# A change to a kernel

A Trainium2 kernel in raw Bass. Each change is traced through the code before it is run; then its result is given, and at the end why.

## The inputs

From the reference program:

~~~python
kernel_name = 'mk_lm_tower_d1_tok_ids512_r4_189e75'
~~~

The reference program's inputs, by name, type and shape:

~~~text
x: int32 [128, 128]
L0_tok_weight: float32 [12500, 128]
L0_tok_num_value: int32 [12500]
L0_tok_is_num: bool [12500]
L0_attn_Wq: float32 [128, 512]
L0_attn_Wkv: float32 [128, 1024]
L0_attn_scale: float32 [8]
L0_attn_mix_pre: float32 [8, 8]
L0_attn_mix_post: float32 [8, 8]
L0_attn_Wout: float32 [512, 128]
L0_attn_bout: float32 [128]
L0_ffn_Wr_sp: float32 [128, 8]
L0_ffn_br_sp: float32 [8]
L0_ffn_Wr_fq: float32 [128, 8]
L0_ffn_br_fq: float32 [8]
L0_ffn_Ws1: float32 [128, 512]
L0_ffn_bs1: float32 [512]
L0_ffn_Ws2: float32 [512, 128]
L0_ffn_bs2: float32 [128]
L0_ffn_W1_sp: float32 [8, 128, 512]
L0_ffn_b1_sp: float32 [8, 512]
L0_ffn_W2_sp: float32 [8, 512, 128]
L0_ffn_b2_sp: float32 [8, 128]
L0_ffn_W1_fq: float32 [8, 128, 512]
L0_ffn_b1_fq: float32 [8, 512]
L0_ffn_W2_fq: float32 [8, 512, 128]
L0_ffn_b2_fq: float32 [8, 128]
~~~

## The kernel

This version passes the check below. Parts that the changes do not touch are left out, as marked.

~~~python
from contextlib import ExitStack
import concourse.bass as bass
from concourse import mybir
F32 = mybir.dt.float32
F32R = mybir.dt.float32r
BF16 = mybir.dt.bfloat16
I32 = mybir.dt.int32
U8 = mybir.dt.uint8
ALU = mybir.AluOpType
ACT = mybir.ActivationFunctionType
X_AXIS = mybir.AxisListType.X
P = 128
VOCAB, D = 12500, 128
B, N = 128, 128
TILES = B * N // P
H, DH = 8, 64
HD = H * DH
HC = HD // P
E, FF = 8, 512
FC = FF // P
CAP = 1280
ROWS = E * CAP
BANKS = 2
RE = BANKS * E
# ... lines 25 to 31 left out
DROPPED = 1 << 20
# ... lines 33 to 35 left out
def need(eng, sem, count, most=None):
    if isinstance(count, int):
        if most is not None:
            count = min(count, most)
        if count <= 0:
            return
    eng.wait_ge(sem, count)
def need_apart(eng, sem, count):
    need(eng, sem, count)
    if not isinstance(count, int):
        eng.nop(nofuse=True)
class Chain:
    def __init__(self, eng, sem):
        self.eng, self.sem, self.n, self.at = eng, sem, 0, None
# ... lines 50 to 66 stand in the diff
        _, _, per, before = self.at
        assert self.n - before == per, (self.n - before, per)
        self.n = before + per * rounds
        self.at = None
def pipelined(eng, step, body, first, last, lead, end, chain=None, per=0):
# ... lines 72 to 82 left out
def build(nc, x, weight, num_value, is_num, Wq, Wkv, scale, mix_pre, mix_post, Wout, bout,
# ... lines 84 to 86 left out
    sent = [nc.dram_tensor(f"sent_{b}", (ROWS, D), F32).ap() for b in ("sp", "fq")]
    answered = [nc.dram_tensor(f"answered_{b}", (ROWS, D), F32).ap() for b in ("sp", "fq")]
    with ExitStack() as whole:
        def keep(name, shape, dt=F32):
            return whole.enter_context(nc.sbuf_tensor(name, shape, dt))
        ident = keep("ident", [P, P])
        h_sb = keep("h_sb", [P, TILES * D])
        ids = keep("ids", [P, B], I32)
        slots = keep("slots", [P, TILES * BANKS], I32)
        gates = keep("gates", [P, TILES * BANKS])
# ... lines 97 to 107 left out
        for which, weights in enumerate(((W1_sp, b1_sp, W2_sp, b2_sp), (W1_fq, b1_fq, W2_fq, b2_fq), (Ws1, bs1, Ws2, bs2))):
            feed_forward(nc, which, *weights, bs2, sent, answered, ident, h_sb, slots, gates, norm2, acc,
                         out.rearrange("b n d -> (b n) d"))
def setup(nc, x, weight, num_value, is_num, Wq, Wkv, scale, mix_pre, mix_post, Wout,
# ... lines 112 to 115 left out
    with ExitStack() as s:
        def sb(name, shape, dt=F32):
            return s.enter_context(nc.sbuf_tensor(name, shape, dt))
        def sem(name):
            return s.enter_context(nc.semaphore(name))
# ... lines 121 to 168 left out
        def _(sp):
# ... lines 170 to 187 left out
        def _(pool):
# ... lines 189 to 205 left out
        def _(act):
            for n, (ps, hi) in enumerate(((ps_m, "M_hi"), (ps_n, "N_hi"))):
                act.wait_ge(s_M, n + 1)
                nc.scalar.activation(mats[hi][:, :], ps[:, :], ACT.Copy).then_inc(s_hi, 1)
            with act.Fori(0, chunks // 2) as i:
                for k in range(2):
# ... lines 212 to 214 left out
                    act.dma_start(t_t[:, bass.ds(i * (2 * CH) + k * CH, CH)], rows[k][:, :]).then_inc(s_put[k], 16)
# ... lines 216 to 218 left out
        def _(pe):
# ... lines 220 to 231 left out
            nc.tensor.transpose(ps_c[:, 256:384], idx_f[:, :], ident[:, :]).then_inc(s_coefd, 1)
# ... lines 233 to 241 left out
        def _(dve):
# ... lines 243 to 245 left out
            nc.vector.tensor_scalar(spre[:, :], pre[:, :], sc[:, 0:1], None, ALU.mult).then_inc(s_coef, 1)
# ... lines 247 to 254 left out
            for w, (src, co) in enumerate(((wqT, cpre), (wo, cpost))):
                for c in range(HC):
                    nc.vector.tensor_tensor(mixed[w * HC + c][:, :, :], src[:, c, :].unsqueeze(1).to_broadcast([P, H, D]),
                                            co[:, c, :].unsqueeze(2).to_broadcast([P, H, D]), ALU.mult).then_inc(s_mixed, 1)
# ... lines 259 to 269 left out
            with dve.Fori(0, chunks // 2) as i:
                link.enter(i, 0, per)
                for k in range(2):
# ... lines 273 to 284 left out
                    need_apart(dve, s_sine, 2 * i + (k + 1))
                    nc.vector.copy_predicated(rows[k][:, :].rearrange("p (r d) -> p r d", r=VC),
                                              mask_c[k][:, :].unsqueeze(2).to_broadcast([VP, VC, D]),
                                              sines[k][:, :].rearrange("p (r d) -> p r d", r=VC)).then_inc(s_done, 1)
# ... lines 289 to 296 stand in the diff
        def pb(name, cols):
            return s.enter_context(nc.psum_tensor(name, [P, cols], F32))
        def sem(name):
            return s.enter_context(nc.semaphore(name))
        got = [sb(f"got{k}", [P, D]) for k in range(8)]
        gi = [sb(f"gi{k}", [P, 4], I32) for k in range(2)]
        x1 = [sb(f"x1_{k}", [P, 2 * D]) for k in range(2)]
        xT_hi = sb("xT_hi", [P, 4, 2 * N], F32R)
        xT_lo = sb("xT_lo", [P, 4, 2 * N], F32R)
# ... lines 306 to 308 left out
        expd = [sb(f"expd{k}", [P, H * N]) for k in range(2)]
        total = [sb(f"total{k}", [P, H]) for k in range(4)]
        rtotal = [sb(f"rtotal{k}", [P, H]) for k in range(2)]
        prob = [sb(f"prob{k}", [P, H * N]) for k in range(2)]
# ... lines 313 to 319 stand in the diff
        mv2 = [sb(f"mv2_{k}", [P, 4, 2]) for k in range(2)]
        var = sb("var", [P, 8])
        rstd = [sb(f"rstd{k}", [P, 8]) for k in range(2)]
        power = sb("power", [P, 8])
        wr = sb("wr", [P, RE])
        br_b = sb("br_b", [P, RE])
        tri = sb("tri", [P, P], BF16)
# ... lines 327 to 347 stand in the diff
        ps_x = pb("ps_x", 512)
        ps_o = pb("ps_o", 512)
        names = ("scored", "copied", "maxed", "expd", "rtot", "normed", "turned", "turn_out", "u_made", "u_out",
                 "pv", "h1", "w_made", "w_hi", "w_lo", "x_made", "x_turned", "xhi", "xlo", "stat1", "stat2",
                 "rstd", "x2", "x2_turned", "x2T", "logit", "logit_out", "chosen", "cum", "cum_out", "routed",
                 "gate_in", "gate_exp", "resid", "const", "cload", "chain", "pchain")
        S = {n: sem("a_" + n) for n in names}
        s_got = [sem(f"a_got{k}") for k in range(8)]
        s_sent = [sem(f"a_sent{k}") for k in range(8)]
        block = s.enter_context(nc.Block())
        def live(i, k):
            return not isinstance(i, int) or 0 <= BODY * i + k < TILES
        def tile(i, k):
            return i * BODY + k
        def group(i, k):
# ... lines 363 to 368 stand in the diff
            sp.dma_start(wr[:, E:RE], Wr_fq).then_inc(S["cload"], 16)
            sp.dma_start(br_b[:, 0:E], br_sp.rearrange("(o e) -> o e", o=1).to_broadcast([P, E])).then_inc(S["cload"], 16)
            sp.dma_start(br_b[:, E:RE], br_fq.rearrange("(o e) -> o e", o=1).to_broadcast([P, E])).then_inc(S["cload"], 16)
            sp.dma_start(bout_b[:, :], bout.rearrange("(o e) -> o e", o=1).to_broadcast([P, D])).then_inc(S["cload"], 16)
        @block.gpsimd
        def _(pool):
            link = Chain(pool, S["pchain"])
            link.inc(nc.gpsimd.memset(power[:, :], -0.5))
# ... lines 377 to 383 stand in the diff
            link(nc.gpsimd.affine_select(out=tri[:, :], in_=tri[:, :], compare_op=ALU.is_ge, fill=0.0,
                                         base=0, pattern=[[1, P]], channel_multiplier=-1))
            pool.wait_ge(S["cload"], 80)
            nc.gpsimd.memset(var[:, :], 1.0).then_inc(S["const"], 1)
# ... lines 388 to 399 stand in the diff
                    nc.gpsimd.indirect_dma_start(
# ... lines 401 to 415 stand in the diff
                    if live(i, k + 4):
                        need(pool, S["stat1"], quad(i, k + 4) + 1)
                    if live(i, k - 8):
                        need(pool, S["stat2"], quad(i, k - 8) + 1)
                    need(pool, S["x_made"], group(i, k), GROUPS)
                    need(pool, S["x2"], group(i, k - 12), GROUPS)
                    if not isinstance(i, int):
                        pool.nop(nofuse=True)
                    m1, m2 = mv1[(k // 4 + 1) % 2], mv2[(k // 4) % 2]
# ... lines 425 to 460 stand in the diff
                    need(pe, S["w_lo"], group(i, k) * 4 + 4)
                    cols = slice(b * N, (b + 1) * N)
                    hi, lo = xT_hi[:, m % 4, cols], xT_lo[:, m % 4, cols]
                    for n, (lhs, rhs) in enumerate(((hi, w_hi), (hi, w_lo), (lo, w_hi))):
                        r = rhs[m % 2][:, b, :, :].rearrange("p g j -> p (g j)")
                        for half in range(2):
                            mm = nc.tensor.matmul(ps_s[:, half * 512:(half + 1) * 512], lhs,
                                                  r[:, half * 512:(half + 1) * 512], start=(n == 0), stop=(n == 2))
                    mm.then_inc(S["scored"], 1)
                if live(i, k - 3):
                    need(pe, S["normed"], tile(i, k - 2))
                    need(pe, S["u_out"], tile(i, k - 3))
# ... lines 473 to 478 stand in the diff
                    for q in (2 * (k % 2), 2 * (k % 2) + 1):
                        need(pe, S["w_lo"], group(i, 2 * m) * 4 + q - 1)
                        for g in (2 * q, 2 * q + 1):
                            o = ps_w[q % 2][:, (g % 2) * 256:(g % 2 + 1) * 256]
# ... lines 483 to 485 left out
                            mm = nc.tensor.matmul(o, M_hi, xT_lo[:, m % 4, :], start=False, stop=True)
                        mm.then_inc(S["w_made"], 1)
                if live(i, k - 4):
                    need(pe, S["turn_out"], tile(i, k - 3))
                    need(pe, S["u_out"], tile(i, k - 3))
# ... lines 491 to 498 stand in the diff
                    mm.then_inc(S["pv"], 1)
                if live(i, k - 3):
                    m, b = (k - 3) // 2, (k - 3) % 2
                    need(pe, S["turn_out"], tile(i, k - 2))
                    cols = slice(b * N, (b + 1) * N)
                    hi, lo = xT_hi[:, m % 4, cols], xT_lo[:, m % 4, cols]
                    for n, (lhs, rhs) in enumerate(((hi, "N_hi"), (hi, "N_lo"), (lo, "N_hi"))):
                        for half in range(2):
# ... lines 507 to 525 stand in the diff
        def _(act):
            def step(i, k):
                j = k % 4
                def exps(heads):
                    for g in heads:
                        ins = nc.scalar.activation(expd[(k - 1) % 2][:, g * N:(g + 1) * N],
                                                   masked[(k - 1) % 2][:, g * N:(g + 1) * N], ACT.Exp,
# ... lines 533 to 552 stand in the diff
                    exps(range(0, 3))
                if live(i, k - 3):
                    need(act, S["turned"], tile(i, k - 2))
                    need(act, S["pv"], tile(i, k - 4))
                    nc.scalar.activation(probT[(k - 3) % 2][:, :], ps_ut[:, :], ACT.Copy).then_inc(S["turn_out"], 1)
                if live(i, 2 * (k // 2 + 1)):
                    m = k // 2 + 1
                    for q in (2 * (k % 2), 2 * (k % 2) + 1):
                        need(act, S["w_made"], group(i, 2 * m) * 4 + q + 1)
                        need(act, S["scored"], tile(i, 2 * m) - 2)
# ... lines 563 to 572 stand in the diff
        def _(dve):
            link = Chain(dve, S["chain"])
            dve.wait_ge(S["const"], 1)
            link(nc.vector.tensor_copy(rank[:, :], rank_i[:, :]))
# ... lines 577 to 649 stand in the diff
                        need(dve, S["w_hi"], group(i, 2 * m) * 4 + q + 1)
# ... lines 651 to 667 stand in the diff
                        n2 = norm2[:, bass.ds(tile(i, k - 10) * 2, 8)].rearrange("p (t c) -> p t c", c=2)
# ... lines 669 to 704 stand in the diff
    routed = which < 2
    name = ("sp", "fq", "sh")[which]
    G = 2 * P
    EACH = ROWS // E // G if routed else B * N // G
    GROUPS = EACH * E if routed else EACH
    BODY, FIRST, LAST = (2 * EACH, 1, GROUPS // (2 * EACH) - 1) if routed else (4, 1, GROUPS // 4 - 1)
    RING = EACH if routed else 2
    LOADS = 64
    with ExitStack() as s:
        def sb(n, shape, dt=F32):
            return s.enter_context(nc.sbuf_tensor(f"{name}_{n}", shape, dt))
        def sem(n):
            return s.enter_context(nc.semaphore(f"{name}_{n}"))
# ... lines 718 to 724 left out
        xT_hi = [sb(f"xT_hi{k}", [P, G], F32R) for k in range(2)]
        xT_lo = [sb(f"xT_lo{k}", [P, G], F32R) for k in range(2)]
# ... lines 727 to 731 left out
        ps_x = [s.enter_context(nc.psum_tensor(f"{name}_ps_x{k}", [P, 512], F32)) for k in range(2)]
        ps_h = [s.enter_context(nc.psum_tensor(f"{name}_ps_h{k}", [P, FC, G], F32)) for k in range(2)]
        ps_o = [s.enter_context(nc.psum_tensor(f"{name}_ps_o{k}", [P, 512], F32)) for k in range(2)]
        S = {n: sem(n) for n in ("w_hi", "w_lo", "rows", "turned", "xhi", "xlo", "up", "gelu", "down", "part",
                                 "out", "added", "index")}
        s_w = [sem(f"w{k}") for k in range(2)]
        s_in = [sem(f"in{k}") for k in range(RING)] if routed else []
# ... lines 739 to 741 left out
        def live(i, k):
            return not isinstance(i, int) or 0 <= BODY * i + k < GROUPS
        def group(i, k):
            return i * BODY + k
# ... lines 746 to 754 left out
        def tile(i, t):
            return i * (BODY * TILES // GROUPS) + t
# ... lines 757 to 761 left out
        def _(sp):
            if which == 0:
                sp.dma_start(part[0][:, 0, :], bs2.rearrange("(o d) -> o d", o=1).to_broadcast([P, D])).then_inc(S["index"], 16)
            def step(i, k):
# ... lines 766 to 780 left out
                if routed and live(i, k + 4):
                    need(sp, S["turned"], group(i, k + 4) - RING + 1)
                    sp.dma_start(rows[(k + 4) % RING][:, :, :],
                                 dram_rows(sent[which], i, k + 4)).then_inc(s_in[(k + 4) % RING], 16)
# ... lines 785 to 792 left out
        def _(pe):
            def step(i, k):
                if live(i, k + 1):
# ... lines 796 to 801 left out
                    for b in range(2):
                        mm = nc.tensor.transpose(ps_x[c][:, b * P:(b + 1) * P], rows[(k + 1) % RING][:, b, :], ident[:, :])
                    mm.then_inc(S["turned"], 1)
                if live(i, k):
# ... lines 806 to 809 left out
                    for f in range(FC):
# ... lines 811 to 813 left out
                        mm = nc.tensor.matmul(ps_h[c][:, f, :], hi, xT_lo[c][:, :], start=False, stop=True)
                    mm.then_inc(S["up"], 1)
                if live(i, k - 1):
# ... lines 817 to 819 left out
                    for b in range(2):
                        for f in range(FC):
                            mm = nc.tensor.matmul(ps_o[c][:, b * D:(b + 1) * D], hid[c][:, f, b * P:(b + 1) * P],
# ... lines 823 to 826 left out
        def _(act):
            def step(i, k):
# ... lines 829 to 833 left out
                if live(i, k):
# ... lines 835 to 837 left out
                    for f in range(FC):
                        ins = nc.scalar.activation(hid[c][:, f, :], ps_h[c][:, f, :], ACT.Gelu, bias=b1_c[side(k)][:, f:f + 1])
# ... lines 840 to 842 left out
        def _(dve):
            def step(i, k):
                a = k + 2
                if opens(a) and live(i, a):
                    c = side(a)
                    e = expert(i, a)
                    dve.wait_ge(s_w[c], (i + a // EACH // 2 + 1) * LOADS if routed else LOADS)
# ... lines 850 to 852 left out
                    nc.vector.tensor_tensor(w1_lo[c][:, :], w1[c][:, :], w1_hi[c][:, :].bitcast(F32), ALU.subtract).then_inc(S["w_lo"], 1)
                if not routed and live(i, k + 2):
                    need(dve, S["turned"], group(i, k) + 1)
                    for b in range(2):
                        t = tile(i, 2 * (k + 2) + b)
                        ins = nc.vector.tensor_scalar(rows[k % 2][:, b, :], h_sb[:, bass.ds(t * D, D)],
                                                      norm2[:, bass.ds(t * 2, 1)], norm2[:, bass.ds(t * 2 + 1, 1)],
                                                      ALU.subtract, ALU.mult)
                    ins.then_inc(S["rows"], 1)
                if live(i, k + 1):
                    c = (k + 1) % 2
                    need(dve, S["xhi"], group(i, k) + 2)
                    nc.vector.tensor_tensor(xT_lo[c][:, :], ps_x[c][:, 0:G], xT_hi[c][:, :].bitcast(F32), ALU.subtract).then_inc(S["xlo"], 1)
                if which == 1 and live(i, k - 1):
                    for t in gathered(k - 1):
# ... lines 868 to 870 left out
                        nc.vector.scalar_tensor_tensor(a, back[t % 8][:, :], gates[:, bass.ds(n * 2, 1)], a,
                                                       ALU.mult, ALU.add).then_inc(S["added"], 1)
                if live(i, k - 1):
                    c = (k - 1) % 2
                    if which == 2:
                        need(dve, S["out"], group(i, k) - 2)
                        for b in range(2):
# ... lines 878 to 880 left out
                            ins = nc.vector.scalar_tensor_tensor(part[c][:, b, :], back[t % 8][:, :], gates[:, bass.ds(n * 2 + 1, 1)],
                                                                 acc[:, bass.ds(n * D, D)], ALU.mult, ALU.add)
                        ins.then_inc(S["part"], 1)
# ... lines 884 to 890 left out
                    nc.vector.tensor_tensor(res[c][:, :, :], ps_o[c][:, 0:G].rearrange("p (b d) -> p b d", b=2), plus,
                                            ALU.add).then_inc(S["out"], 1)
            pipelined(dve, step, BODY, FIRST, LAST, 4, GROUPS + 2)
        @block.gpsimd
        def _(pool):
            if which == 0:
                pool.wait_ge(S["index"], 16)
                per = TILES // 16
                with pool.Fori(0, 16) as i:
                    at = bass.ds(i * (per * D), per * D)
                    nc.gpsimd.tensor_tensor(acc[:, at].rearrange("p (t d) -> p t d", t=per),
                                            h_sb[:, at].rearrange("p (t d) -> p t d", t=per),
                                            part[0][:, 0, :].unsqueeze(1).to_broadcast([P, per, D]), ALU.add).then_inc(S["added"], 1)
# ... lines 904 to 906 left out
            def step(i, k):
# ... lines 908 to 916 left out
                nc.gpsimd.tensor_copy(back_i[c][:, 0:2 * len(ts)], slots[:, bass.ds(tile(i, ts[0]) * 2, 2 * len(ts))]).then_inc(S["index"], 1)
                need_apart(pool, S["index"], group(i, a) + 1)
                for n, t in enumerate(ts):
                    if which == 1:
                        need_apart(pool, S["added"], tile(i, t) - 7)
                    nc.gpsimd.indirect_dma_start(back[t % 8][:, :], None, answered[bank],
# ... lines 923 to 930 stand in the diff
        "L0_ffn_b1_sp", "L0_ffn_W2_sp", "L0_ffn_b2_sp", "L0_ffn_W1_fq", "L0_ffn_b1_fq", "L0_ffn_W2_fq", "L0_ffn_b2_fq"]
def kernel(**inputs):
    import numpy as np
# ... lines 934 to 945 left out
~~~

## The check

Each version is built for the chip and then run in the instruction-level simulator with its race detector on. The run must end, and the outputs must be finite and agree with the reference within bounds. A version can fail by a data race, a semaphore race, a deadlock, NaN or inf, wrong values, a read of memory that it has not written, or a refusal by the build. The simulator fills memory that was never written with NaN and refuses most reads of bytes that still belong to an earlier tile.

## Change 1, to the kernel above

~~~diff
--- before.py
+++ after.py
@@ -50,17 +50,17 @@
     def inc(self, ins):
         self.n += 1
         ins.then_inc(self.sem, 1)
-    def wait(self):
+    def wait(self, apart=False):
         if self.at is None:
             self.eng.wait_ge(self.sem, self.n)
         else:
             i, first, per, before = self.at
             self.eng.wait_ge(self.sem, i * per + (self.n - first * per))
-    def __call__(self, ins, apart=False):
+            if apart:
+                self.eng.nop(nofuse=True)
+    def __call__(self, ins):
         self.inc(ins)
         self.wait()
-        if apart and self.at is not None:
-            self.eng.nop(nofuse=True)
     def enter(self, i, first, per):
         self.at = (i, first, per, self.n)
     def leave(self, rounds):
@@ -289,8 +289,10 @@
                 link.leave(chunks // 2)
 def attention(nc, bout, Wr_sp, br_sp, Wr_fq, br_fq, table, sent, ident, h_sb, ids, slots, gates, norm2,
               mats, masked, off_diag):
-    BODY, FIRST, LAST, LEAD, END = 8, 3, 14, 12, TILES + 18
+    BODY, FIRST, LAST, LEAD, END = 16, 2, 7, 12, TILES + 21
     GROUPS, QUADS = TILES // 2, TILES // 4
+    BATCH = 8
+    LOGIT_COL, CUM_COL = D, D + BATCH * RE
     with ExitStack() as s:
         def sb(name, shape, dt=F32):
             return s.enter_context(nc.sbuf_tensor(name, shape, dt))
@@ -313,7 +315,7 @@
         probT = [sb(f"probT{k}", [P, H * N]) for k in range(2)]
         u = [sb(f"u{k}", [P, H * D]) for k in range(2)]
         bout_b = sb("bout_b", [P, D])
-        x2 = [sb(f"x2_{k}", [P, D]) for k in range(8)]
+        x2 = [sb(f"x2_{k}", [P, D]) for k in range(16)]
         x2T = sb("x2T", [P, 4 * N])
         stat = [sb(f"stat{k}", [P, 6]) for k in range(8)]
         mv1 = [sb(f"mv1_{k}", [P, 4, 2]) for k in range(2)]
@@ -327,21 +329,20 @@
         ones = sb("ones", [P, P], BF16)
         rank = sb("rank", [P, E])
         rank_i = sb("rank_i", [P, E], I32)
-        logits = sb("logits", [P, 4 * RE])
-        work = sb("work", [P, 4 * RE])
-        work2 = sb("work2", [P, 4 * RE])
-        expo = sb("expo", [P, 4 * RE])
-        chosen = sb("chosen", [P, 4 * RE], BF16)
-        counts = sb("counts", [P, 8 * RE])
-        before = sb("before", [P, 5 * RE])
-        top = sb("top", [P, 8])
-        gate = sb("gate", [P, 8])
-        key = sb("key", [P, 8])
-        place = sb("place", [P, 8])
-        slot = sb("slot", [P, 8])
-        over = sb("over", [P, 8])
-        kept = sb("kept", [P, 8])
-        to_row = [sb(f"to_row{k}", [P, 8], I32) for k in range(2)]
+        logits = sb("logits", [P, BATCH * RE])
+        work = sb("work", [P, BATCH * RE])
+        work2 = sb("work2", [P, BATCH * RE])
+        expo = sb("expo", [P, BATCH * RE])
+        chosen = sb("chosen", [P, (BATCH + 1) * RE], BF16)
+        counts = sb("counts", [P, (BATCH + 1) * RE])
+        carry = sb("carry", [P, RE])
+        top = sb("top", [P, BATCH * BANKS])
+        gate = sb("gate", [P, BATCH * BANKS])
+        key = sb("key", [P, BATCH * BANKS])
+        place = sb("place", [P, BATCH * BANKS])
+        slot = sb("slot", [P, BATCH * BANKS])
+        over = sb("over", [P, BATCH * BANKS])
+        to_row = [sb(f"to_row{k}", [P, BATCH * BANKS], I32) for k in range(2)]
         ps_s = pb("ps_s", H * N)
         ps_ut = pb("ps_ut", H * D)
         ps_w = [pb(f"ps_w{k}", 512) for k in range(2)]
@@ -363,6 +364,10 @@
             return i * (BODY // 2) + k // 2
         def quad(i, k):
             return i * (BODY // 4) + k // 4
+        def batch(i, k):
+            return i * (BODY // BATCH) + k // BATCH
+        def landed(i, k):
+            return (i * (BODY // 8) + k // 8 + 1) * 16
         @block.sync
         def _(sp):
             sp.dma_start(wr[:, 0:E], Wr_sp).then_inc(S["cload"], 16)
@@ -377,7 +382,8 @@
             link.inc(nc.gpsimd.memset(ones[:, :], 1.0))
             link.inc(nc.gpsimd.memset(tri[:, :], 1.0))
             link.inc(nc.gpsimd.iota(rank_i[:, :], [[-1, E]], base=E, channel_multiplier=0))
-            link.inc(nc.gpsimd.memset(before[:, :], 0.0))
+            link.inc(nc.gpsimd.memset(carry[:, :], 0.0))
+            link.inc(nc.gpsimd.memset(chosen[:, :], 0.0))
             for m in (*mv1, *mv2):
                 link.inc(nc.gpsimd.memset(m[:, :, :], 1.0))
             link.wait()
@@ -388,12 +394,19 @@
             pool.wait_ge(S["const"], 1)
             def step(i, k):
                 j = k % 4
+                if live(i, k - 2):
+                    need(pool, S["rtot"], tile(i, k - 1))
+                    need(pool, S["turned"], tile(i, k - 3))
+                    nc.gpsimd.tensor_tensor(prob[k % 2][:, :].rearrange("p (g j) -> p g j", g=H),
+                                            expd[k % 2][:, :].rearrange("p (g j) -> p g j", g=H),
+                                            rtotal[k % 2][:, :].unsqueeze(2).to_broadcast([P, H, N]),
+                                            ALU.mult).then_inc(S["normed"], 1)
                 if live(i, k + 10):
                     if (k + 10) % 4 == 0:
                         q = quad(i, k + 10)
                         if (not isinstance(i, int)) or q >= 2:
                             for b in range(4):
-                                pool.wait_ge(s_got[(k + 10 + b) % 8], (i + (k + 10 + b) // 8) * 16)
+                                pool.wait_ge(s_got[(k + 10 + b) % 8], landed(i, k + 2 + b))
                         link(nc.gpsimd.tensor_copy(gi[((k + 10) // 4) % 2][:, :], ids[:, bass.ds(tile(i, k + 10), 4)]))
                     need(pool, S["x_made"], group(i, k + 2) + 1)
                     need_apart(pool, S["resid"], tile(i, k + 3))
@@ -401,15 +414,8 @@
                         got[(k + 10) % 8][:, :], None, table,
                         bass.IndirectOffsetOnAxis(ap=gi[((k + 10) // 4) % 2][:, (k + 10) % 4:(k + 10) % 4 + 1], axis=0),
                     ).then_inc(s_got[(k + 10) % 8], 16)
-                if live(i, k - 2):
-                    need(pool, S["rtot"], tile(i, k - 1))
-                    need(pool, S["turned"], tile(i, k - 3))
-                    nc.gpsimd.tensor_tensor(prob[k % 2][:, :].rearrange("p (g j) -> p g j", g=H),
-                                            expd[k % 2][:, :].rearrange("p (g j) -> p g j", g=H),
-                                            rtotal[k % 2][:, :].unsqueeze(2).to_broadcast([P, H, N]),
-                                            ALU.mult).then_inc(S["normed"], 1)
                 if live(i, k + 7):
-                    pool.wait_ge(s_got[(k + 7) % 8], (i + ((k + 7) // 8 + 1)) * 16)
+                    pool.wait_ge(s_got[(k + 7) % 8], landed(i, k + 7))
                     nc.gpsimd.tensor_tensor(h_sb[:, bass.ds(tile(i, k + 7) * D, D)], got[(k + 7) % 8][:, :],
                                             bout_b[:, :], ALU.add).then_inc(S["resid"], 1)
                 if j == 0 and (live(i, k + 4) or live(i, k - 8)):
@@ -425,36 +431,39 @@
                     link.inc(nc.gpsimd.tensor_scalar(var[:, 0:4], m1[:, :, 1], 1.0, EPS, ALU.mult, ALU.add))
                     link(nc.gpsimd.tensor_scalar(var[:, 4:8], m2[:, :, 1], 1.0, EPS, ALU.mult, ALU.add))
                     nc.gpsimd.tensor_tensor(rstd[(k // 4) % 2][:, :], var[:, :], power[:, :], ALU.pow).then_inc(S["rstd"], 1)
-                if live(i, k - 14):
-                    need_apart(pool, S["routed"], quad(i, k - 14) + 1)
+                if live(i, k - 21):
+                    t = k - 21
+                    need_apart(pool, S["routed"], batch(i, t) + 1)
                     for b in range(BANKS):
-                        c = ((k - 14) % 4) * BANKS + b
+                        c = (t % BATCH) * BANKS + b
                         nc.gpsimd.indirect_dma_start(
-                            sent[b], bass.IndirectOffsetOnAxis(ap=to_row[((k - 14) // 4) % 2][:, c:c + 1], axis=0),
-                            x2[(k - 14) % 8][:, :], None, bounds_check=ROWS - 1, oob_is_err=False,
-                        ).then_inc(s_sent[(k - 14) % 8], 16)
+                            sent[b], bass.IndirectOffsetOnAxis(ap=to_row[(t // BATCH) % 2][:, c:c + 1], axis=0),
+                            x2[t % 16][:, :], None, bounds_check=ROWS - 1, oob_is_err=False,
+                        ).then_inc(s_sent[t // 2 % 8], 16)
             pipelined(pool, step, BODY, FIRST, LAST, LEAD, END, link, PCHAIN)
             for k in range(8):
-                pool.wait_ge(s_sent[k], TILES // 8 * 32)
+                pool.wait_ge(s_sent[k], TILES // 16 * 64)
         @block.tensor
         def _(pe):
             pe.wait_ge(S["const"], 1)
             def step(i, k):
                 j = k % 4
                 if j == 0 and live(i, k - 12):
-                    q = quad(i, k - 12)
-                    need(pe, S["x2T"], q + 1)
+                    need(pe, S["x2T"], quad(i, k - 12) + 1)
                     need(pe, S["h1"], tile(i, k - 4), TILES)
                     for b in range(4):
-                        mm = nc.tensor.matmul(ps_o[:, 128 + b * RE:128 + (b + 1) * RE], x2T[:, b * N:(b + 1) * N],
-                                              wr[:, :], start=True, stop=True)
+                        c = LOGIT_COL + ((k - 12) % BATCH + b) * RE
+                        mm = nc.tensor.matmul(ps_o[:, c:c + RE], x2T[:, b * N:(b + 1) * N], wr[:, :], start=True, stop=True)
                     mm.then_inc(S["logit"], 1)
-                if j == 1 and live(i, k - 13):
-                    q = quad(i, k - 13)
-                    need(pe, S["chosen"], q + 1)
+                if k % BATCH == 2 and live(i, k - 18):
+                    need(pe, S["chosen"], batch(i, k - 18) + 1)
                     need(pe, S["h1"], tile(i, k - 4), TILES)
-                    nc.tensor.matmul(ps_o[:, 192:192 + 4 * RE], tri[:, :], chosen[:, :], start=True, stop=True)
-                    nc.tensor.matmul(ps_o[:, 256:256 + 4 * RE], ones[:, :], chosen[:, :], start=True, stop=True).then_inc(S["cum"], 1)
+                    end = CUM_COL + (BATCH + 1) * RE
+                    nc.tensor.matmul(ps_o[:, CUM_COL:end], tri[:, :], chosen[:, :], start=True, stop=False)
+                    for d in range(1, BATCH + 1):
+                        mm = nc.tensor.matmul(ps_o[:, CUM_COL + d * RE:end], ones[:, :], chosen[:, 0:(BATCH + 1 - d) * RE],
+                                              start=False, stop=(d == BATCH))
+                    mm.then_inc(S["cum"], 1)
                 if live(i, k):
                     m, b = k // 2, k % 2
                     need(pe, S["copied"], tile(i, k))
@@ -473,6 +482,14 @@
                     for g in range(H):
                         mm = nc.tensor.transpose(ps_ut[:, g * N:(g + 1) * N], prob[(k - 3) % 2][:, g * N:(g + 1) * N], ident[:, :])
                     mm.then_inc(S["turned"], 1)
+                if k % 2 and live(i, k + 3):
+                    m = group(i, k + 3)
+                    need(pe, S["x_made"], m + 1)
+                    need(pe, S["xlo"], m)
+                    need(pe, S["x2T"], quad(i, k - 11) + 1, QUADS)
+                    for b in range(2):
+                        mm = nc.tensor.transpose(ps_x[:, b * N:(b + 1) * N], x1[((k + 3) // 2) % 2][:, b * D:(b + 1) * D], ident[:, :])
+                    mm.then_inc(S["x_turned"], 1)
                 if live(i, 2 * (k // 2 + 1)):
                     m = k // 2 + 1
                     need(pe, S["xlo"], group(i, 2 * m) + 1)
@@ -491,8 +508,8 @@
                     need(pe, S["h1"], tile(i, k - 4))
                     if j == 0 and live(i, k - 12):
                         need(pe, S["logit_out"], quad(i, k - 12) + 1)
-                    if j == 1 and live(i, k - 13):
-                        need(pe, S["cum_out"], quad(i, k - 13) + 1)
+                    if k % BATCH == 2 and live(i, k - 18):
+                        need(pe, S["cum_out"], batch(i, k - 18) + 1)
                     for g in range(H):
                         mm = nc.tensor.matmul(ps_o[:, 0:D], probT[k % 2][:, g * N:(g + 1) * N],
                                               u[k % 2][:, g * D:(g + 1) * D], start=(g == 0), stop=(g == H - 1))
@@ -507,19 +524,11 @@
                             mm = nc.tensor.matmul(ps_ut[:, half * 512:(half + 1) * 512], lhs,
                                                   mats[rhs][:, half * 512:(half + 1) * 512], start=(n == 0), stop=(n == 2))
                     mm.then_inc(S["u_made"], 1)
-                if k % 2 and live(i, k + 3):
-                    m = group(i, k + 3)
-                    need(pe, S["x_made"], m + 1)
-                    need(pe, S["xlo"], m)
-                    need(pe, S["x2T"], quad(i, k - 11) + 1, QUADS)
-                    for b in range(2):
-                        mm = nc.tensor.transpose(ps_x[:, b * N:(b + 1) * N], x1[((k + 3) // 2) % 2][:, b * D:(b + 1) * D], ident[:, :])
-                    mm.then_inc(S["x_turned"], 1)
                 if j == 2 and live(i, k - 10):
                     need(pe, S["x2"], group(i, k - 10) + 2)
                     need(pe, S["xlo"], group(i, k + 2) + 1, GROUPS)
                     for b in range(4):
-                        mm = nc.tensor.transpose(ps_x[:, b * N:(b + 1) * N], x2[(k - 10 + b) % 8][:, :], ident[:, :])
+                        mm = nc.tensor.transpose(ps_x[:, b * N:(b + 1) * N], x2[(k - 10 + b) % 16][:, :], ident[:, :])
                     mm.then_inc(S["x2_turned"], 1)
             pipelined(pe, step, BODY, FIRST, LAST, LEAD, END)
         @block.scalar
@@ -533,20 +542,15 @@
                                                    bias=nmax[(k - 1) % 2][:, g:g + 1],
                                                    accum_out=total[(k - 1) % 4][:, g:g + 1])
                     return ins
+                if live(i, k - 4):
+                    need(act, S["u_made"], tile(i, k - 3))
+                    need(act, S["pv"], tile(i, k - 5))
+                    nc.scalar.activation(u[k % 2][:, :], ps_ut[:, :], ACT.Copy).then_inc(S["u_out"], 1)
                 if j == 3 and live(i, k - 11):
                     q = quad(i, k - 11)
                     need(act, S["x2_turned"], q + 1)
                     need(act, S["logit"], q)
                     nc.scalar.activation(x2T[:, :], ps_x[:, :], ACT.Copy).then_inc(S["x2T"], 1)
-                if k % 2 == 0 and live(i, k + 2):
-                    m = group(i, k + 2)
-                    need(act, S["x_turned"], m + 1)
-                    need(act, S["u_made"], tile(i, k + 2) - 6)
-                    nc.scalar.activation(xT_hi[:, (k // 2 + 1) % 4, :], ps_x[:, 0:2 * N], ACT.Copy).then_inc(S["xhi"], 1)
-                if live(i, k - 4):
-                    need(act, S["u_made"], tile(i, k - 3))
-                    need(act, S["pv"], tile(i, k - 5))
-                    nc.scalar.activation(u[k % 2][:, :], ps_ut[:, :], ACT.Copy).then_inc(S["u_out"], 1)
                 if live(i, k - 1):
                     need(act, S["maxed"], tile(i, k))
                     need(act, S["normed"], tile(i, k - 2))
@@ -563,10 +567,15 @@
                         nc.scalar.activation(w_hi[m % 2][:, :, 2 * q:2 * q + 2, :].rearrange("p b g j -> p g b j"),
                                              ps_w[q % 2][:, :].rearrange("p (g b j) -> p g b j", g=2, b=2),
                                              ACT.Copy).then_inc(S["w_hi"], 1)
+                if k % 2 and live(i, k + 3):
+                    m = group(i, k + 3)
+                    need(act, S["x_turned"], m + 1)
+                    need(act, S["u_made"], tile(i, k + 3) - 6)
+                    nc.scalar.activation(xT_hi[:, ((k + 3) // 2) % 4, :], ps_x[:, 0:2 * N], ACT.Copy).then_inc(S["xhi"], 1)
                 if live(i, k - 1):
                     exps(range(3, 8)).then_inc(S["expd"], 1)
-                if j == 0 and live(i, k - 12):
-                    need(act, S["gate_in"], quad(i, k - 12) + 1)
+                if k % BATCH == 1 and live(i, k - 17):
+                    need(act, S["gate_in"], batch(i, k - 17) + 1)
                     nc.scalar.activation(expo[:, :], work[:, :], ACT.Exp).then_inc(S["gate_exp"], 1)
             pipelined(act, step, BODY, FIRST, LAST, LEAD, END)
         @block.vector
@@ -577,73 +586,37 @@
             def by_expert(t):
                 return t[:, :].rearrange("p (n e) -> p n e", e=E)
             def over_experts(t):
-                return t[:, :].unsqueeze(2).to_broadcast([P, 4 * BANKS, E])
+                return t[:, :].unsqueeze(2).to_broadcast([P, BATCH * BANKS, E])
             def step(i, k):
                 j = k % 4
                 if live(i, k - 2):
                     need(dve, S["expd"], tile(i, k - 1))
                     need(dve, S["normed"], tile(i, k - 3))
                     nc.vector.reciprocal(rtotal[k % 2][:, :], total[(k - 2) % 4][:, :]).then_inc(S["rtot"], 1)
-                routing = j == 0 and live(i, k - 12)
-                if routing:
+                if j == 0 and live(i, k - 12):
+                    c = (k - 12) % BATCH * RE
                     need(dve, S["logit"], quad(i, k - 12) + 1)
-                    nc.vector.tensor_tensor(logits[:, :].rearrange("p (t e) -> p t e", t=4),
-                                            ps_o[:, 128:128 + 4 * RE].rearrange("p (t e) -> p t e", t=4),
+                    nc.vector.tensor_tensor(logits[:, c:c + 4 * RE].rearrange("p (t e) -> p t e", t=4),
+                                            ps_o[:, LOGIT_COL + c:LOGIT_COL + c + 4 * RE].rearrange("p (t e) -> p t e", t=4),
                                             br_b[:, :].unsqueeze(1).to_broadcast([P, 4, RE]), ALU.add).then_inc(S["logit_out"], 1)
-                placing = j == 1 and live(i, k - 13)
-                if placing:
-                    need(dve, S["cum"], quad(i, k - 13) + 1)
-                    nc.vector.tensor_copy(counts[:, :], ps_o[:, 192:192 + 8 * RE]).then_inc(S["cum_out"], 1)
-                if k % 2 == 0 and live(i, k + 2):
-                    m = group(i, k + 2)
-                    need(dve, S["xhi"], m + 1)
-                    c = (k // 2 + 1) % 4
-                    nc.vector.tensor_tensor(xT_lo[:, c, :], ps_x[:, 0:2 * N], xT_hi[:, c, :].bitcast(F32), ALU.subtract).then_inc(S["xlo"], 1)
+                if k % BATCH == 2 and live(i, k - 18):
+                    need(dve, S["cum"], batch(i, k - 18) + 1)
+                    nc.vector.tensor_tensor(counts[:, :].rearrange("p (t e) -> p t e", e=RE),
+                                            ps_o[:, CUM_COL:CUM_COL + (BATCH + 1) * RE].rearrange("p (t e) -> p t e", e=RE),
+                                            carry[:, :].unsqueeze(1).to_broadcast([P, BATCH + 1, RE]), ALU.add).then_inc(S["cum_out"], 1)
+                route = iter(router(i, k))
                 if live(i, k):
                     need(dve, S["scored"], tile(i, k + 1))
                     need_apart(dve, S["expd"], tile(i, k - 1))
                     nc.vector.copy_predicated(masked[k % 2][:, :].rearrange("p (g j) -> p g j", g=H),
                                               off_diag[:, :].unsqueeze(1).to_broadcast([P, H, N]),
                                               ps_s[:, :].rearrange("p (g j) -> p g j", g=H)).then_inc(S["copied"], 1)
+                next(route, None)
+                if live(i, k):
                     need(dve, S["copied"], tile(i, k + 1))
                     nc.vector.tensor_reduce(nmax[k % 2][:, :], masked[k % 2][:, :].rearrange("p (g j) -> p g j", g=H),
                                             X_AXIS, ALU.max, negate=True).then_inc(S["maxed"], 1)
-                if routing:
-                    need(dve, S["logit_out"], quad(i, k - 12) + 1)
-                    link(nc.vector.tensor_reduce(top[:, :], by_expert(logits), X_AXIS, ALU.max))
-                    link.inc(nc.vector.tensor_tensor(by_expert(work2), by_expert(logits), over_experts(top), ALU.is_equal))
-                    nc.vector.tensor_tensor(by_expert(work), by_expert(logits), over_experts(top), ALU.subtract).then_inc(S["gate_in"], 1)
-                    link.wait()
-                    link(nc.vector.tensor_tensor(by_expert(work2), by_expert(work2),
-                                                 rank[:, :].unsqueeze(1).to_broadcast([P, 4 * BANKS, E]), ALU.mult))
-                    link(nc.vector.tensor_reduce(key[:, :], by_expert(work2), X_AXIS, ALU.max))
-                    nc.vector.tensor_tensor(by_expert(chosen), rank[:, :].unsqueeze(1).to_broadcast([P, 4 * BANKS, E]),
-                                            over_experts(key), ALU.is_equal).then_inc(S["chosen"], 1)
-                if placing:
-                    need(dve, S["cum_out"], quad(i, k - 13) + 1)
-                    need(dve, S["gate_exp"], quad(i, k - 13) + 1)
-                    link(nc.vector.tensor_reduce(gate[:, :], by_expert(expo), X_AXIS, ALU.add))
-                    link.inc(nc.vector.reciprocal(gate[:, :], gate[:, :]))
-                    for t in range(4):
-                        link(nc.vector.tensor_tensor(before[:, (t + 1) * RE:(t + 2) * RE], before[:, t * RE:(t + 1) * RE],
-                                                     counts[:, (4 + t) * RE:(5 + t) * RE], ALU.add))
-                    link(nc.vector.tensor_tensor(counts[:, 0:4 * RE], counts[:, 0:4 * RE], before[:, 0:4 * RE], ALU.add))
-                    link.inc(nc.vector.tensor_copy(before[:, 0:RE], before[:, 4 * RE:5 * RE]))
-                    link(nc.vector.tensor_tensor(work2[:, :], counts[:, 0:4 * RE], chosen[:, :], ALU.mult))
-                    link(nc.vector.tensor_reduce(place[:, :], by_expert(work2), X_AXIS, ALU.add))
-                    link.inc(nc.vector.tensor_scalar(key[:, :], key[:, :], -float(CAP), float(ROWS - 1), ALU.mult, ALU.add))
-                    link.inc(nc.vector.tensor_scalar(over[:, :], place[:, :], CAP + 0.5, float(DROPPED), ALU.is_gt, ALU.mult))
-                    link.inc(nc.vector.tensor_scalar(kept[:, :], place[:, :], CAP + 0.5, None, ALU.is_lt))
-                    link(nc.vector.tensor_scalar(slot[:, :], place[:, :], float(CAP), None, ALU.min))
-                    link(nc.vector.tensor_tensor(slot[:, :], slot[:, :], key[:, :], ALU.add))
-                    c = tile(i, k - 13) * BANKS
-                    link.inc(nc.vector.tensor_copy(slots[:, bass.ds(c, 8)], slot[:, :]))
-                    link.inc(nc.vector.tensor_tensor(gates[:, bass.ds(c, 8)], kept[:, :], gate[:, :], ALU.mult))
-                    q = quad(i, k - 13)
-                    if (not isinstance(i, int)) or q >= 2:
-                        for b in range(4):
-                            dve.wait_ge(s_sent[(k - 13 + b) % 8], (i + (k - 13) // 8) * 32)
-                    nc.vector.tensor_tensor(to_row[((k - 13) // 4) % 2][:, :], slot[:, :], over[:, :], ALU.add).then_inc(S["routed"], 1)
+                next(route, None)
                 if live(i, 2 * (k // 2 + 1)):
                     m = k // 2 + 1
                     for q in (2 * (k % 2), 2 * (k % 2) + 1):
@@ -651,17 +624,17 @@
                         dst, hi = (w[m % 2][:, :, 2 * q:2 * q + 2, :].rearrange("p b g j -> p g b j") for w in (w_lo, w_hi))
                         nc.vector.tensor_tensor(dst, ps_w[q % 2][:, :].rearrange("p (g b j) -> p g b j", g=2, b=2),
                                                 hi.bitcast(F32), ALU.subtract).then_inc(S["w_lo"], 1)
+                next(route, None)
                 if j in (1, 2) and live(i, k - 8 - (j == 1)):
                     t0 = k - 8 - (j == 1)
                     if j == 1:
                         need(dve, S["rstd"], quad(i, k) + 2)
+                    need(dve, s_sent[t0 // 2 % 8], i * 64 + t0 // 16 * 64)
                     for b in range(2):
                         t = t0 + b
-                        if (not isinstance(i, int)) or tile(i, t) >= 8:
-                            dve.wait_ge(s_sent[t % 8], (i + t // 8) * 32)
                         a = ((t // 4) % 2, t % 4)
                         mean, rs = mv2[a[0]][:, a[1], 0:1], rstd[a[0]][:, 4 + a[1]:5 + a[1]]
-                        ins = nc.vector.tensor_scalar(x2[t % 8][:, :], h_sb[:, bass.ds(tile(i, t) * D, D)], mean, rs,
+                        ins = nc.vector.tensor_scalar(x2[t % 16][:, :], h_sb[:, bass.ds(tile(i, t) * D, D)], mean, rs,
                                                       ALU.subtract, ALU.mult)
                     ins.then_inc(S["x2"], 1)
                     if j == 2:
@@ -669,36 +642,94 @@
                         a = ((k - 10) // 4) % 2
                         link.inc(nc.vector.tensor_copy(n2[:, :, 0], mv2[a][:, :, 0]))
                         link.inc(nc.vector.tensor_copy(n2[:, :, 1], rstd[a][:, 4:8]))
-                if k % 2 and live(i, k + 3):
+                if k % 2 == 0 and live(i, k + 4):
                     need(dve, S["rstd"], quad(i, k) + 2)
-                    need(dve, S["x_turned"], group(i, k + 1))
+                    need(dve, S["x_turned"], group(i, k + 2))
                     for b in range(2):
-                        t = k + 3 + b
+                        t = k + 4 + b
                         a = ((t // 4) % 2, t % 4)
                         mean, rs = mv1[a[0]][:, a[1], 0:1], rstd[(t // 4 - 1) % 2][:, a[1]:a[1] + 1]
-                        ins = nc.vector.tensor_scalar(x1[((k + 3) // 2) % 2][:, b * D:(b + 1) * D], got[t % 8][:, :], mean, rs,
+                        ins = nc.vector.tensor_scalar(x1[((k + 4) // 2) % 2][:, b * D:(b + 1) * D], got[t % 8][:, :], mean, rs,
                                                       ALU.subtract, ALU.mult)
                     ins.then_inc(S["x_made"], 1)
                 if live(i, k + 8):
-                    dve.wait_ge(s_got[k % 8], (i + (k // 8 + 2)) * 16)
-                    link(nc.vector.bn_stats(stat[j][:, :], got[k % 8][:, :]), apart=True)
+                    dve.wait_ge(s_got[k % 8], landed(i, k + 8))
+                    link.inc(nc.vector.bn_stats(stat[j][:, :], got[k % 8][:, :]))
+                if live(i, k - 4):
+                    hk = h_sb[:, bass.ds(tile(i, k - 4) * D, D)]
+                    need(dve, S["pv"], tile(i, k - 3))
+                    need(dve, S["resid"], tile(i, k - 3))
+                    nc.vector.tensor_tensor(hk, ps_o[:, 0:D], hk, ALU.add).then_inc(S["h1"], 1)
+                if live(i, k + 8):
+                    link.wait(apart=True)
                     ins = nc.vector.bn_aggr(mv1[((k + 8) // 4) % 2][:, k % 4, :], stat[j][:, :])
                     if j == 3:
                         ins.then_inc(S["stat1"], 1)
                     else:
                         link.inc(ins)
                 if live(i, k - 4):
-                    hk = h_sb[:, bass.ds(tile(i, k - 4) * D, D)]
-                    need(dve, S["pv"], tile(i, k - 3))
-                    need(dve, S["resid"], tile(i, k - 3))
-                    nc.vector.tensor_tensor(hk, ps_o[:, 0:D], hk, ALU.add).then_inc(S["h1"], 1)
                     need_apart(dve, S["h1"], tile(i, k - 3))
-                    link(nc.vector.bn_stats(stat[4 + j][:, :], hk), apart=True)
+                    link.inc(nc.vector.bn_stats(stat[4 + j][:, :], hk))
+                if k % 2 and live(i, k + 3):
+                    need(dve, S["xhi"], group(i, k + 3) + 1)
+                    c = ((k + 3) // 2) % 4
+                    nc.vector.tensor_tensor(xT_lo[:, c, :], ps_x[:, 0:2 * N], xT_hi[:, c, :].bitcast(F32), ALU.subtract).then_inc(S["xlo"], 1)
+                if live(i, k - 4):
+                    link.wait(apart=True)
                     ins = nc.vector.bn_aggr(mv2[((k - 4) // 4) % 2][:, k % 4, :], stat[4 + j][:, :])
                     if j == 3:
                         ins.then_inc(S["stat2"], 1)
                     else:
                         link.inc(ins)
+                for _ in route:
+                    pass
+            def router(i, k):
+                at = k % BATCH
+                if not live(i, k - 16 - at):
+                    return
+                if at == 0:
+                    need(dve, S["logit_out"], quad(i, k - 12) + 1)
+                    link.inc(nc.vector.tensor_reduce(top[:, :], by_expert(logits), X_AXIS, ALU.max))
+                    yield
+                    link.wait()
+                    link.inc(nc.vector.tensor_tensor(by_expert(work2), by_expert(logits), over_experts(top), ALU.is_equal))
+                    nc.vector.tensor_tensor(by_expert(work), by_expert(logits), over_experts(top), ALU.subtract).then_inc(S["gate_in"], 1)
+                    yield
+                    link.wait()
+                    link.inc(nc.vector.tensor_tensor(by_expert(work2), by_expert(work2),
+                                                     rank[:, :].unsqueeze(1).to_broadcast([P, BATCH * BANKS, E]), ALU.mult))
+                if at == 1:
+                    link.wait()
+                    link.inc(nc.vector.tensor_reduce(key[:, :], by_expert(work2), X_AXIS, ALU.max))
+                    yield
+                    link.wait()
+                    nc.vector.tensor_tensor(by_expert(chosen)[:, 0:BATCH * BANKS, :], rank[:, :].unsqueeze(1).to_broadcast([P, BATCH * BANKS, E]),
+                                            over_experts(key), ALU.is_equal).then_inc(S["chosen"], 1)
+                if at == 2:
+                    need(dve, S["cum_out"], batch(i, k - 18) + 1)
+                    link.inc(nc.vector.tensor_tensor(work2[:, :], counts[:, 0:BATCH * RE], chosen[:, 0:BATCH * RE], ALU.mult))
+                    link.inc(nc.vector.tensor_copy(carry[:, :], counts[:, BATCH * RE:(BATCH + 1) * RE]))
+                    yield
+                    link.wait()
+                    link.inc(nc.vector.tensor_scalar(key[:, :], key[:, :], -float(CAP), float(ROWS - 1), ALU.mult, ALU.add))
+                    link.inc(nc.vector.tensor_reduce(place[:, :], by_expert(work2), X_AXIS, ALU.add))
+                    yield
+                    need(dve, S["gate_exp"], batch(i, k - 18) + 1)
+                    link.inc(nc.vector.tensor_reduce(gate[:, :], by_expert(expo), X_AXIS, ALU.add))
+                if at == 3:
+                    link.wait()
+                    link.inc(nc.vector.reciprocal(gate[:, :], gate[:, :]))
+                    link.inc(nc.vector.tensor_scalar(over[:, :], place[:, :], CAP + 0.5, float(DROPPED), ALU.is_gt, ALU.mult))
+                    yield
+                    link.wait()
+                    link.inc(nc.vector.scalar_tensor_tensor(slot[:, :], place[:, :], float(CAP), key[:, :], ALU.min, ALU.add))
+                    c = tile(i, k - 19) * BANKS
+                    link.inc(nc.vector.scalar_tensor_tensor(gates[:, bass.ds(c, BATCH * BANKS)], place[:, :], CAP + 0.5, gate[:, :],
+                                                            ALU.is_lt, ALU.mult))
+                    yield
+                    link.wait()
+                    link.inc(nc.vector.tensor_copy(slots[:, bass.ds(c, BATCH * BANKS)], slot[:, :]))
+                    nc.vector.tensor_tensor(to_row[((k - 19) // BATCH) % 2][:, :], slot[:, :], over[:, :], ALU.add).then_inc(S["routed"], 1)
             pipelined(dve, step, BODY, FIRST, LAST, LEAD, END, link, VCHAIN)
             link.wait()
 def feed_forward(nc, which, W1, b1, W2, b2, bs2, sent, answered, ident, h_sb, slots, gates, norm2, acc, out):
@@ -923,8 +954,8 @@
                                                  bass.IndirectOffsetOnAxis(ap=back_i[c][:, 2 * n + bank:2 * n + bank + 1], axis=0)
                                                  ).then_inc(s_back[t % 8], 16)
             pipelined(pool, step, BODY, FIRST, LAST, 4, GROUPS + 2)
-PCHAIN = 6
-VCHAIN = 74
+PCHAIN = 12
+VCHAIN = 92
 _INS = ["x", "L0_tok_weight", "L0_tok_num_value", "L0_tok_is_num", "L0_attn_Wq", "L0_attn_Wkv", "L0_attn_scale",
         "L0_attn_mix_pre", "L0_attn_mix_post", "L0_attn_Wout", "L0_attn_bout", "L0_ffn_Wr_sp", "L0_ffn_br_sp",
         "L0_ffn_Wr_fq", "L0_ffn_br_fq", "L0_ffn_Ws1", "L0_ffn_bs1", "L0_ffn_Ws2", "L0_ffn_bs2", "L0_ffn_W1_sp",
~~~

### Trace

1. Diff in order.
 - `Chain.wait` takes over `apart`.
 - Attention constants: BODY 16, FIRST 2, LAST 7, END TILES+21, BATCH 8, LOGIT_COL 128, CUM_COL 256.
 - `x2` grows to 16 buffers; router buffers widen to 8 tiles; `carry` replaces `before`; `kept` goes.
 - `batch` and `landed` added; `carry` and `chosen` memsets added.
 - Pool: `prob` moves ahead of the gather; the send moves to k-21 with `s_sent[t // 2 % 8]`.
 - PE: logit columns, chained `cum` matmuls, `x_turned` moved ahead of `w_made`.
 - ACT: `u_out` first, `xhi` at odd k, `expo` every 8 steps.
 - DVE: router becomes a generator; `xlo`, `x_made` and the bn ops move; the `s_sent` wait before `to_row` goes.
 - PCHAIN 12, VCHAIN 92.

2. Loop range. `pipelined` is left out. The old LAST 14 with BODY 8 must be exclusive, since an inclusive last trip reaches k=119 and k+10=129. The new loop thus covers 32..111: 111+10=121 < 128 and 32-21=11 >= 0, so every `live` in the loop holds. The last send is k=148, inside END=149.

3. Chain counts. Pool in 16 steps: four `gi` copies plus 4×2 `var` ops = 12. DVE: bn_stats 16+16, linked bn_aggr 12+12, `n2` 4×2 = 64. Router per batch: at 0 three, at 1 one, at 2 five, at 3 five = 14; twice is 28. 64+28 = 92. Both constants agree.

4. PSUM columns of `ps_o`: pv 0..127, logits 128..255, cum 256..399, inside 512. Does a `start=True` clear another open group's written bits? The Trainium skill on PSUM says such a matmul clears the whole bank's bits but not its data. The cum group is nine consecutive PE matmuls and pv's eight are consecutive too, so no group is open across another. The tri matmul covers 144 columns; d=1 writes 128 from `chosen[:, 0:128]`, d=8 writes 16. Block t gets tri·c[t] plus all earlier totals; block 8 gets tri·0 plus the batch total. The zero comes from `memset(chosen)` before `const`, which PE awaits. `carry` then adds earlier batches. The arithmetic equals the old running `before`.

5. Bank conflicts on `ps_o`. Logit at k awaits h1 for tiles through k-5, and pv at k awaits `logit_out`. The cum matmuls at k=18,26,…,130 are likewise followed by pv's `cum_out` wait. In the tail pv ends at k=131. Logit 136 needs x2T 32, which needs x2 written by DVE at 133 and 134, behind `logit_out` of 132. Cum 138 needs `chosen` of 137, after `logit_out` of 136. Ordered.

6. The removed `s_sent` wait before `to_row`. Does a batch overwrite offsets that a scatter still reads? Buffer 0 serves tiles 0..7, sent at pool steps 21..28, and is rewritten at DVE k=35 for tiles 16..23. Before that, x2 for tiles 16..23 is made at k=25, 26, 29, 30, each pair behind `need(dve, s_sent[t0 // 2 % 8], i * 64 + t0 // 16 * 64)`. For t0=16: semaphore 0, value 64, that is two tiles × two banks × 16. All four pairs of tiles 0..7 are awaited by k=30. In the loop, k=1 gives t0=-8, semaphore 4, value (i-1)*64: correct for tile 16(i-1)+8. Could later DMAs fill the count? Tile 16's sends need `routed` from k=35, after that wait. The final wait, 512, is 16 tiles × 2 × 16. The suspicion closes on the x2 wait.

7. `x2` reuse: tile t's scatter starts at pool t+21 and its buffer is rewritten at DVE t+24 or t+25 behind the same wait. No cycle, as the send depends on `routed` at DVE step at most t+19.

8. Router hazards. At 0: `top`, wait, `work2` equal, wait, multiply. At 1: wait, `key`, wait, `chosen`. At 2: `work2` from counts after `cum_out`; wait; `place` and `key`; `gate` behind `gate_exp`. At 3: wait, reciprocal and `over`; wait, `slot` and `gates`; wait, `slots` and `to_row`. Every read follows a wait on its writer. `scalar_tensor_tensor` min-then-add and is_lt-then-multiply match the old pairs. `logits` is overwritten at k=20, after the k=18 `gate_exp` wait that follows `gate_in`. `expo` is rewritten only behind the next `gate_in` at DVE k=24. `carry` written at k=18 is awaited in the second section, before its read at k=26.

9. Transposes through `ps_x`. `x_made` at even k handles tile k+4; PE at k+1 transposes tile k+4. `x_turned` awaits xlo m and x2T `quad(i, k - 11) + 1`: at k=4a+1 that is a-2, the quads turned by step 4a-2; at k=4a+3 it is the quad turned one step earlier. `x2_turned` awaits `group(i, k + 2) + 1` xlo, the group turned at k-1. Each reuse is covered. ACT's `xhi` awaits u_made k-3, so tile k-4, last user of the ring slot, is done; DVE's `xlo` follows `xhi`.

10. Deadlock, odd step k. PE `x_turned` needs `x_made` from DVE k-1 and xlo from k-2. `w_made` needs xlo from an earlier step. ACT `u_out` needs PE k-1; probT needs `turned`, which needs ACT's `u_out` of the same step, now issued first. `w_hi` follows, then `xhi`, then DVE `w_lo` and, later, `xlo`. At even k with j=0, DVE `x_made` needs pool `rstd` of the same step, which needs `rtot` (DVE's first op), the `stat1` from k-1 and `x_made` from k-2. No cycle. Prologue: x_made of tile 0 at k=-4 needs rstd 1, issued by pool at -4; gather of tile 8 at -2 needs x_made 1. Satisfied.

11. Gathers: `landed(i, k+2+b)` equals the old (i + (k+10+b)//8)*16 rescaled to two slot rounds per body. `prob` moved earlier awaits `turned` of PE k-1 only.

12. Space: x2 adds 4 KiB per partition and router buffers roughly 2 KiB; the total cannot be formed, as allocations are left out. Whether the builder wants a nop between the register wait and `scalar_tensor_tensor` is not shown.

13. Forecast: no fault follows from the printed lines. The riskiest access is the `to_row` rewrite without its own wait, closed by the x2 wait on `s_sent` five steps earlier. Residual doubt lies with the build. A pass is expected.

Verdict before the run: it passes the check (chance of passing: 80 in 100).

### Result

The version passed the check.

## Why change 1 passed

A near version failed with a semaphore race:

~~~text
SemaphoreRace: DVE (I-10146) waits for semaphore $169 a_sent4 >= 448, which can be met by Pool (I-1801) (incremented it to 432), Pool (I-1804) (incremented it to 448) and also by Pool (I-1864) (incremented it to 464), Pool (I-1867) (incremented it to 480): on hardware the wait may pass after either.
~~~

From that version to this one:

~~~diff
--- before.py
+++ after.py
@@ -440,8 +440,8 @@
                             sent[b], bass.IndirectOffsetOnAxis(ap=to_row[(t // BATCH) % 2][:, c:c + 1], axis=0),
                             x2[t % 16][:, :], None, bounds_check=ROWS - 1, oob_is_err=False,
-                        ).then_inc(s_sent[t % 8], 16)
+                        ).then_inc(s_sent[t // 2 % 8], 16)
             pipelined(pool, step, BODY, FIRST, LAST, LEAD, END, link, PCHAIN)
             for k in range(8):
-                pool.wait_ge(s_sent[k], TILES // 8 * 32)
+                pool.wait_ge(s_sent[k], TILES // 16 * 64)
         @block.tensor
         def _(pe):
@@ -529,5 +529,5 @@
                     need(pe, S["xlo"], group(i, k + 2) + 1, GROUPS)
                     for b in range(4):
-                        mm = nc.tensor.transpose(ps_x[:, b * N:(b + 1) * N], x2[(k - 10 + b) % 8][:, :], ident[:, :])
+                        mm = nc.tensor.transpose(ps_x[:, b * N:(b + 1) * N], x2[(k - 10 + b) % 16][:, :], ident[:, :])
                     mm.then_inc(S["x2_turned"], 1)
             pipelined(pe, step, BODY, FIRST, LAST, LEAD, END)
@@ -630,8 +630,7 @@
                     if j == 1:
                         need(dve, S["rstd"], quad(i, k) + 2)
+                    need(dve, s_sent[t0 // 2 % 8], i * 64 + t0 // 16 * 64)
                     for b in range(2):
                         t = t0 + b
-                        if (not isinstance(i, int)) or tile(i, t) >= 16:
-                            dve.wait_ge(s_sent[t % 8], BANKS * landed(i, t - 16))
                         a = ((t // 4) % 2, t % 4)
                         mean, rs = mv2[a[0]][:, a[1], 0:1], rstd[a[0]][:, 4 + a[1]:5 + a[1]]
~~~

The code's riskiest place is the count that guards reuse of `x2` and `to_row` while scatters are in flight. The message applies the rule: a wait must not be satisfiable by increments that are ordered neither after it nor after those it means. The Trainium skill on DMA agrees, since two transfers in flight on one semaphore can fill each other's count.

The near version signalled tile t on `s_sent[t % 8]`, but with sixteen buffers it waited only for tile t-16. Semaphore 4 then serves tiles 4, 12, ..., at 32 each. The value 448 is fourteen tiles, through 108, so the waiter makes `x2` for 124. Tile 116 gives the competing 464 and 480. Its sends, at Pool step 137, need `routed` from DVE step 131, while the wait stands at DVE step 133, so nothing orders them after the wait, and nothing orders their increments after those of tile 108. In mid-loop, Pool's `rtot` wait for `prob` held the sends back; it is gone in the tail.

With `s_sent[t // 2 % 8]` a semaphore carries one pair of tiles per sixteen. `need(dve, s_sent[t0 // 2 % 8], i * 64 + t0 // 16 * 64)` asks for all earlier increments. The next ones are the scatters of t0 and t0+1 themselves, which need `routed`, hence logits, hence the `x2` written after this wait. Nothing else can meet the count.

The trace in hindsight. The forecast was right. Step 6 decided it: it asked "Could later DMAs fill the count?" and closed it on `routed`, for tile 16; that step did not trace the tail, where the near version broke.

Step 7 is false: "rewritten at DVE t+24 or t+25". Tile 3's buffer is rewritten for tile 19 at k=26, which is t+23. The order still holds through the wait.

Step 11 is false: "awaits `turned` of PE k-1 only". `prob` also awaits `rtot`, from DVE step k.

Step 12 is false: "roughly 2 KiB". The printed shapes add 1216 bytes.

Steps 2 and 12 rested on left-out lines. The pass settles the space and nop doubts for the build and simulator; the chip was not run.

To carry over. When a change deepens a buffer ring, check that every further increment of a completion semaphore is ordered after the wait or after the increments the wait counts, and check it in the epilogue, where other waits that kept the engines in step have ended.
